# A change to a kernel

A Trainium2 kernel in raw Bass. Each change is traced through the code before it is run; then its result is given, and at the end why.

## The inputs

From the reference program:

~~~python
kernel_name = 'mk_adj_resnorm_d2_adj_r2_8d173a'
~~~

The reference program's inputs, by name, type and shape:

~~~text
x: float32 [64, 128, 256]
adj: int32 [128, 128]
L0_gnn_W_heads: float32 [4, 256, 256]
L0_gnn_a_heads: float32 [4, 512]
L0_gnn_W_out: float32 [1024, 256]
L0_gnn_a_out: float32 [512]
L0_gnn_w1: float32 [256, 256]
L0_gnn_b1: float32 [256]
L0_gnn_w2: float32 [256, 256]
L0_gnn_b2: float32 [256]
L0_gnn_ln_gamma: float32 [256]
L0_gnn_ln_beta: float32 [256]
L1_gnn_Wq: float32 [256, 256]
L1_gnn_bq: float32 [256]
L1_gnn_Wk: float32 [256, 256]
L1_gnn_bk: float32 [256]
L1_gnn_Wv: float32 [256, 256]
L1_gnn_bv: float32 [256]
L1_gnn_Wo: float32 [256, 256]
L1_gnn_bo: float32 [256]
~~~

## The kernel

This version passes the check below. Parts that the changes do not touch are left out, as marked.

~~~python
from contextlib import ExitStack
import concourse.bass as bass
from concourse import mybir
F32 = mybir.dt.float32
F32R = mybir.dt.float32r
BF16 = mybir.dt.bfloat16
I32 = mybir.dt.int32
ALU = mybir.AluOpType
ACT = mybir.ActivationFunctionType
AX = mybir.AxisListType.X
P = 128
F = 256
KC = F // P
G = 2
HA = 4
O1 = HA * F
K1 = O1 // P
HM = 8
DH = F // HM
RT = P // DH
OB = HM // RT
MASKED = -1e11
SLOPE = 0.01
EPS = 1e-5
LAGS = {"X": 0, "A": 1, "B": 2, "D": 3, "C": 4, "E": 5}
LOW = 32
# ... lines 27 to 33 stand in the diff
    ("x1_t", "b7", "D", "x1_t_low"), ("add2_scores", "b4", "B", "leaky2"), ("qk_probs_t_1", "d0", "C", "qk_pt_ready_1"),
    ("q", "b5", "D", "q_ready"), ("mha_t", "b6", "C", "mha_t_low"), ("f_t", "b4", "X", "f_t_low"),
    ("k", "b7", "D", "k_ready"), ("p2_t", "b5", "B", "p2_t_ready"), ("gat_1", "d0", "A", "gat_ready_1"),
    ("gat2", "b4", "B", "gat2_ready"),
]
PLACE = {product: place for product, place, _, _ in PRODUCTS}
class Count:
    def __init__(self, base, step=0, turn=None):
        self.base, self.step, self.turn = base, step, turn
    def first(self, n):
        return self.turn is None and self.base == n
    def plus(self, n):
        return Count(self.base + n, self.step, self.turn)
    def times(self, n):
        return Count(self.base * n, self.step * n, self.turn)
    def half(self):
        return Count(self.base // 2, self.step // 2, self.turn)
    def value(self):
        return self.base if self.turn is None else self.turn * self.step + self.base
def build(nc, x, xT, adj, W_heads, W_headsT, a_heads, W_out, W_outT, a_out, w1, b1, w2, b2, ln_gamma, ln_beta,
          WqT, bq, WkT, bk, WvT, bv, WoT, bo, eye, pick, pick2, out):
    NB = x.shape[0]
    NG = NB // G
# ... lines 57 to 61 left out
    with ExitStack() as ctx:
        def sb(name, shape, dt=F32):
            return ctx.enter_context(nc.sbuf_tensor(name, shape, dt))
# ... lines 65 to 81 left out
        pick2_r = sb("pick2_r", [4, 2, P], F32R)
        ones_r = sb("ones_r", [P, P], F32R)
        colsum = sb("colsum", [P, F + 2])
# ... lines 85 to 95 stand in the diff
        x_t = parts("x_t", [P, KC, G, P])
        f_t = sb("f_t", [LOW + 2 * HA, G, P], F32R)
        add_p = sb("add_p", [P, HA, G, P])
# ... lines 99 to 104 left out
        gat_g = sb("gat_g", [P, G, O1])
        gat_gp = parts("gat_gp", [P, G, K1, P])
# ... lines 107 to 117 left out
        y2 = shared[:, 1024:2048].rearrange("p (a b n) -> p a b n", a=2, b=G)
        gat2_gp = parts("gat2_gp", [P, KC, G, P])
        hid = sb("hid", [P, KC, G, P])
        hid_p = parts("hid_p", [P, KC, G, P])
# ... lines 122 to 135 left out
        q_s = sb("q_s", [P, OB, G, P])
        k_s = sb("k_s", [P, OB, G, P])
        v_s = sb("v_s", [P, G, HM, DH])
        qk_p = sb("qk_p", [P, RT, OB, G, P])
        qk_max = sb("qk_max", [P, RT, OB * G])
        qk_pt = sb("qk_pt", [P, RT, OB, G, P])
        qk_sum = sb("qk_sum", [P, RT, OB * G])
        qk_rec = sb("qk_rec", [P, RT, OB * G])
        mha_t = parts("mha_t", [P, KC, G, P])
        stats2 = sb("stats2", [P, G, 6])
# ... lines 146 to 151 stand in the diff
        stage_s = qk_pt[:].rearrange("p a b c d -> p (a b c d)")
        stage_s2 = out_s[:].rearrange("p a b c -> p (a b c)")
        stage_wt = gat_g[:].rearrange("p b n -> p (b n)").rearrange("p (h oc c) -> p h oc c", h=HA, oc=KC)
        stage_wot = qk_p[:].rearrange("p a b c d -> p (a b c d)").rearrange("p (oc k) -> p oc k", oc=KC)
        ones = y[:, 0, 0:P]
        pick_f = add_p[0:LOW + 2 * HA].rearrange("p h b m -> p (h b) m")
# ... lines 158 to 161 left out
        small_w = [(w1, w1_w), (w2, w2_w), (WqT, wq_w), (WkT, wk_w), (WvT, wv_w), (WoT, wp_w)]
# ... lines 163 to 169 left out
        for name in ("b4", "b5", "b6", "b7"):
            bank[name] = ctx.enter_context(nc.psum_tensor(name, [P, 512], F32))
        def at(product):
            return bank[PLACE[product]]
        by_name = {}
        def sems(names):
            new = {n: ctx.enter_context(nc.semaphore(n)) for n in names.split()}
            by_name.update(new)
            return new
        pe_done = sems("ffn1_done f_t_done qk_scores_done_0 qk_scores_done_1 ffn2_done add_scores_done_0 "
# ... lines 180 to 196 stand in the diff
        prepared = sems("heads_t_landed heads_landed masks_landed out_landed small_landed pool_constants head_scores "
                        "head_scores_copied wf_high wf_parts idents_ready mask_ready wh_high wh_low out_scores "
                        "out_scores_copied wo_high wo_parts ones_ready sums_done b1_ready small_high small_low")
        def flat(t, names):
            return t.rearrange(f"p {names} -> p ({names})")
        block = ctx.enter_context(nc.Block())
        def iterations(eng, body):
            def one(it):
                g = {s: it.plus(-lag) for s, lag in LAGS.items()}
                live = {s for s, c in g.items() if it.turn is not None or 0 <= c.base < NG}
                body(g, live, it)
# ... lines 208 to 215 left out
        def _(sp):
            sp.dma_start(stage_wt, W_headsT).then_inc(prepared["heads_t_landed"], 16)
            for kc in range(KC):
                sp.dma_start(stage_w.rearrange("p (k h o) -> p k h o", k=KC, h=HA)[:, kc],
                             W_heads.rearrange("h (k p) o -> k p h o", k=KC)[kc]).then_inc(prepared["heads_landed"], 16)
            def body(g, live, it):
                if it.first(1):
                    sp.dma_start(stage_wot, W_outT).then_inc(prepared["out_landed"], 16)
                    sp.dma_start(stage_wo[:, :, 0:F], W_out.rearrange("(k p) n -> p k n", p=P))\
                        .then_inc(prepared["out_landed"], 16)
                if it.first(2):
# ... lines 227 to 236 stand in the diff
                    if g["X"].base >= 2:
                        sp.wait_ge(dve_done["x_t_low"], g["X"].plus(-1).value())
                    sp.dma_start(x_in[:, par], xT[:, g["X"].value()]).then_inc(x_landed[par], 16)
                if "B" in live:
                    par = g["B"].base % 2
                    if g["B"].base >= 2:
                        sp.wait_ge(pool_done["xb_ready"], g["B"].plus(-1).value())
# ... lines 244 to 250 stand in the diff
                sp.wait_ge(stored[par], 16 * (NG // 2))
        @block.tensor
        def _(pe):
            def read(product, it):
                ring = [p for p in PRODUCTS if p[1] == PLACE[product]]
                here = [p[0] for p in ring].index(product)
                for back in range(1, 8 * len(ring)):
                    _, _, stage, last_read = ring[(here - back) % len(ring)]
                    before = it.plus((here - back) // len(ring) - LAGS[stage])
                    if it.turn is not None or 0 <= before.base < NG:
                        return by_name[last_read], before.plus(1).value()
# ... lines 262 to 279 left out
            def body(g, live, it):
                X, A, B, D, C, E = [stage in live for stage in "XABDCE"]
                n_x, n_a, n_b, n_d, n_c, n_e = [g[stage].plus(1).value() for stage in "XABDCE"]
# ... lines 283 to 285 left out
                if it.first(2):
                    pe.wait_ge(prepared["wo_parts"], 1)
                    pe.wait_ge(dve_done["gat_ready_0"], 1)
# ... lines 289 to 301 left out
                if A:
                    pe.wait_ge(dve_done["f_t_low"], n_a)
# ... lines 304 to 316 left out
                if C:
                    pe.wait_ge(act_done["q_ready"], n_c)
                    pe.wait_ge(act_done["k_ready"], n_c)
# ... lines 320 to 335 left out
                if E:
                    pe.wait_ge(*read("proj", it))
                    ps = at("proj")
                    pe.wait_ge(act_done["mha_t_high"], n_e)
                    pe.wait_ge(dve_done["mha_t_low"], n_e)
# ... lines 341 to 344 left out
                if D:
                    pe.wait_ge(*read("ffn1", it))
                    ps = at("ffn1")
                    pe.wait_ge(act_done["gat2_high"], n_d)
                    pe.wait_ge(dve_done["gat2_low"], n_d)
                    for fc in range(KC):
                        mm = split_product(ps[:, fc * F:(fc + 1) * F],
                                           chunks(w1_w, lambda t, k: t[:, k, fc * P:(fc + 1) * P]),
                                           chunks(gat2_gp, lambda t, k: t[:, k].rearrange("p b n -> p (b n)")))
                    mm.then_inc(pe_done["ffn1_done"], 1)
# ... lines 355 to 361 stand in the diff
                    mm.then_inc(pe_done[f"wh2_done_{b}"], 1)
                if B:
                    wh2_product(0)
                if C:
# ... lines 366 to 370 left out
                    mm.then_inc(pe_done["v_done"], 1)
                if D:
                    pe.wait_ge(*read("ffn2", it))
                    ps = at("ffn2")
                    pe.wait_ge(dve_done["hid_low"], n_d)
# ... lines 376 to 402 left out
                if A:
                    pe.wait_ge(dve_done["add_norm"], n_a)
# ... lines 405 to 412 left out
                def qk_probs_transposed(half):
                    pe.wait_ge(*read(f"qk_probs_t_{half}", it))
                    ps = at(f"qk_probs_t_{half}")
                    pe.wait_ge(pool_done[f"qk_norm_{half}"], n_c)
# ... lines 417 to 423 left out
                if B:
                    pe.wait_ge(*read("f2_t", it))
                    ps = at("f2_t")
                    pe.wait_ge(dve_done["f2_low"], n_b)
# ... lines 428 to 430 left out
                def gat_product(b):
                    pe.wait_ge(act_done["wh_ready_1"], n_a)
                    pe.wait_ge(act_done["p_t_ready_1"], n_a)
# ... lines 434 to 449 left out
                if D:
                    pe.wait_ge(*read("x1_t", it))
                    ps = at("x1_t")
                    pe.wait_ge(dve_done["x1_ready"], n_d)
# ... lines 454 to 458 left out
                if B:
                    pe.wait_ge(*read("add2_scores", it))
                    ps = at("add2_scores")
                    pe.wait_ge(dve_done["f2_t_ready"], n_b)
# ... lines 463 to 471 left out
                def qk_product(name, w):
                    pe.wait_ge(act_done["x1_t_high"], n_d)
                    pe.wait_ge(dve_done["x1_t_low"], n_d)
                    pe.wait_ge(*read(name, it))
                    ps = at(name)
                    for ob in range(OB):
                        mm = split_product(ps[:, ob * F:(ob + 1) * F],
                                           chunks(w, lambda t, k: t[:, k, ob * P:(ob + 1) * P]),
                                           chunks(x1_t, lambda t, k: t[:, k].rearrange("p b n -> p (b n)")))
                    mm.then_inc(pe_done[f"{name}_done"], 1)
                if D:
                    qk_product("q", wq_w)
                if C:
# ... lines 485 to 491 stand in the diff
                            for r in range(RT):
                                mm = pe.matmul(ps[r * DH:(r + 1) * DH, c:c + P], v_s[:, b, ob * RT + r, :],
                                               qk_pt[:, r, ob, b, :], start=True, stop=True)
                    mm.then_inc(pe_done["mha_t_done"], 1)
                if X:
                    pe.wait_ge(*read("f_t", it))
                    ps = at("f_t")
                    pe.wait_ge(act_done["x_t_high"], n_x)
                    pe.wait_ge(dve_done["x_t_low"], n_x)
# ... lines 501 to 505 left out
                if B:
                    pe.wait_ge(*read("p2_t", it))
                    ps = at("p2_t")
                    pe.wait_ge(dve_done["add2_norm"], n_b)
# ... lines 510 to 514 left out
                if B:
                    pe.wait_ge(*read("gat2", it))
                    ps = at("gat2")
                    pe.wait_ge(act_done["p2_t_ready"], n_b)
# ... lines 519 to 526 left out
        def _(act):
            act.dma_start(a_cols[:], a_heads).then_inc(prepared["heads_t_landed"], 16)
            act.dma_start(adj_s[:], adj).then_inc(prepared["masks_landed"], 16)
            act.dma_start(ident[:], eye).then_inc(prepared["masks_landed"], 16)
            act.dma_start(pick_f, pick).then_inc(prepared["masks_landed"], 16)
# ... lines 532 to 539 stand in the diff
                    for hp in range(HA // 2):
# ... lines 541 to 561 stand in the diff
                    a.then_inc(act_done[f"wh_ready_{b}"], 1)
                if it.first(1):
                    act.wait_ge(prepared["wh_low"], 1)
                if it.first(2):
                    act.wait_ge(prepared["small_landed"], small_all)
                    for i, (_, pair) in enumerate(small_w):
                        act.activation(pair[0][:], small_stage(i), ACT.Copy).then_inc(prepared["small_high"], 1)
                if A:
                    wh_copy(0)
                    wh_copy(1)
                if A:
                    for hp in range(2):
                        act.wait_ge(pe_done[f"p_t_done_{hp}"], n_a)
# ... lines 575 to 577 left out
                def qk_probs_copy(half):
                    act.wait_ge(pe_done[f"qk_probs_t_done_{half}"], n_c)
                    act.activation(qk_pt[:, 2 * half:2 * half + 2].rearrange("p r o b m -> p (r o b m)"),
                                   at(f"qk_probs_t_{half}")[:], ACT.Copy).then_inc(act_done[f"qk_pt_ready_{half}"], 1)
                if C:
                    qk_probs_copy(0)
                if X:
                    par = g["X"].base % 2
                    act.wait_ge(x_landed[par], g["X"].half().plus(1).times(16).value())
                    act.activation(x_t[0][:].rearrange("p k b n -> p (k b n)"), x_in[:, par], ACT.Copy)\
                        .then_inc(act_done["x_t_high"], 1)
                if it.first(0):
                    act.wait_ge(prepared["masks_landed"], 16 * 4)
                    act.activation(ident_r[:], ident[:], ACT.Copy).then_inc(prepared["idents_ready"], 1)
# ... lines 592 to 598 stand in the diff
                if D:
                    act.wait_ge(pe_done["x1_t_done"], n_d)
                    act.activation(x1_t[0][:].rearrange("p k b n -> p (k b n)"), at("x1_t")[:], ACT.Copy)\
                        .then_inc(act_done["x1_t_high"], 1)
                if B:
                    act.wait_ge(pe_done["add2_scores_done"], n_b)
                    act.activation(flat(add2_p[:], "b m"), at("add2_scores")[:, 0:G * P], ACT.Copy, scale=SLOPE)\
                        .then_inc(act_done["slope2"], 1)
                if A:
                    act.wait_ge(pe_done["gat_done_0"], n_a)
                    act.activation(gat_e[:, 0, :], at("gat_0")[:], ACT.Exp, bias=-1.0).then_inc(act_done["gat_exp_0"], 1)
                if it.first(1):
                    act.wait_ge(prepared["out_scores_copied"], 1)
                    act.activation(wo_w[0][:], stage_wo, ACT.Copy).then_inc(prepared["wo_high"], 1)
                if C:
                    qk_probs_copy(1)
                if B:
# ... lines 616 to 621 stand in the diff
                        a = act.activation(dst[:, ob].rearrange("p b n -> p (b n)"), at(name)[:, ob * F:(ob + 1) * F],
                                           ACT.Identity, bias=bias[:, ob:ob + 1])
                    a.then_inc(act_done[f"{name}_ready"], 1)
                if D:
# ... lines 626 to 639 stand in the diff
                        .then_inc(act_done["p2_t_ready"], 1)
                if A:
                    act.wait_ge(pe_done["gat_done_1"], n_a)
                    act.activation(gat_e[:, 1, :], at("gat_1")[:], ACT.Exp, bias=-1.0).then_inc(act_done["gat_exp_1"], 1)
                if B:
                    act.wait_ge(pe_done["gat2_done"], n_b)
                    act.activation(gat2_e.rearrange("p k b n -> p (k b n)"), at("gat2")[:], ACT.Exp,
                                   bias=-1.0).then_inc(act_done["gat2_exp"], 1)
                if B:
                    act.wait_ge(dve_done["gat2_ready"], n_b)
                    act.activation(gat2_gp[0][:], gat2_g, ACT.Copy).then_inc(act_done["gat2_high"], 1)
            iterations(act, body)
        @block.gpsimd
        def _(pool):
            pool.memset(stage_f[:], 0.0).then_inc(prepared["pool_constants"], 1)
# ... lines 655 to 664 stand in the diff
                pool.wait_ge(vare_ready, n)
                pool.tensor_tensor(rstd[:], vare[:], power[:], ALU.pow).then_inc(rstd_ready, 1)
            def body(g, live, it):
                A, D, C, E = ("A" in live), ("D" in live), ("C" in live), ("E" in live)
                n_a, n_d, n_c, n_e = [g[stage].plus(1).value() for stage in "ADCE"]
                if it.first(2):
                    for i, (_, pair) in enumerate(small_w):
                        pool.wait_ge(prepared["small_high"], i + 1)
                        pool.tensor_tensor(pair[1][:], small_stage(i), pair[0][:].bitcast(F32), ALU.subtract)\
                            .then_inc(prepared["small_low"], 1)
                def qk_normalise(half):
                    pool.wait_ge(act_done[f"qk_exp_{half}"], n_c)
                    pool.wait_ge(dve_done[f"qk_rec_ready_{half}"], n_c)
                    t = qk_p[:, 2 * half:2 * half + 2].rearrange("p r o b m -> p (r o b) m")
                    rec = flat(qk_rec[:, 2 * half:2 * half + 2], "r j")
                    pool.tensor_tensor(t, t, rec.unsqueeze(2).broadcast_to([P, 2 * OB * G, P]), ALU.mult)\
                        .then_inc(pool_done[f"qk_norm_{half}"], 1)
                if D:
                    par = g["D"].base % 2
                    pool.wait_ge(xres_landed[par], g["D"].half().plus(1).times(16).value())
                    for b in range(G):
                        p = pool.tensor_tensor(xb[:, b], x_res[:, par, b], beta_r[:], ALU.add)
                    p.then_inc(pool_done["xb_ready"], 1)
                    inverse_deviation(mv[:, :, 1], vare, dve_done["y_mv"], pool_done["vare_ready"], rstd, pool_done["rstd_ready"], n_d)
                if C:
                    qk_normalise(0)
                if D:
                    inverse_deviation(mv1[:, :, 1], vare1, dve_done["y1_mv"], pool_done["vare1_ready"], rstd1,
                                      pool_done["rstd1_ready"], n_d)
                if C:
                    qk_normalise(1)
                if D:
                    par = g["D"].base % 2
                    pool.wait_ge(dve_done["x1_ready"], n_d)
                    for b in range(G):
                        p = pool.tensor_tensor(x1b[:, par, b], x1[:, b], bo_r[:], ALU.add)
                    p.then_inc(pool_done["x1b_ready"], 1)
# ... lines 702 to 717 stand in the diff
                dve.tensor_copy(stage_f[:, :, c:c + 2 * HA].rearrange("p k (t h) -> p k h t", h=HA), scores)\
                    .then_inc(prepared["head_scores_copied"], 1)
            dve.wait_ge(prepared["head_scores_copied"], 2)
            dve.tensor_copy(wf_w[0][:], stage_f[:]).then_inc(prepared["wf_high"], 1)
            dve.wait_ge(prepared["wf_high"], 1)
            dve.tensor_tensor(wf_w[1][:], stage_f[:], wf_w[0][:].bitcast(F32), ALU.subtract)\
                .then_inc(prepared["wf_parts"], 1)
            dve.wait_ge(prepared["masks_landed"], 16 * 4)
            dve.tensor_scalar(mask4[:], adj_s[:].unsqueeze(1).broadcast_to([P, 4, P]), 0, MASKED, ALU.is_le, ALU.mult)\
                .then_inc(prepared["mask_ready"], 1)
            def row_stats(src, stats, ready):
# ... lines 729 to 731 left out
            def mean_variance(mv, stats, ready):
                for b in range(G):
                    d = dve.bn_aggr(mv[:, b], stats[:, b])
                d.then_inc(ready, 1)
            def body(g, live, it):
                X, A, B, D, C, E = [stage in live for stage in "XABDCE"]
                n_x, n_a, n_b, n_d, n_c, n_e = [g[stage].plus(1).value() for stage in "XABDCE"]
                if it.first(1):
                    dve.wait_ge(prepared["idents_ready"], 3)
                if it.first(2):
# ... lines 742 to 746 left out
                    dve.tensor_tensor(b1_c[:], b1_c[:], bank["d1"][:, 512:512 + KC], ALU.subtract).then_inc(prepared["b1_ready"], 1)
                    dve.wait_ge(prepared["b1_ready"], 1)
                if A:
                    for hp in range(HA // 2):
                        dve.wait_ge(act_done[f"slope_{hp}"], n_a)
# ... lines 752 to 754 left out
                if A:
                    dve.wait_ge(dve_done["leaky_1"], n_a)
                    p3 = add_p[:].rearrange("p h b m -> p (h b) m")
                    dve.tensor_reduce(add_max[:], p3, AX, ALU.max).then_inc(dve_done["add_max_ready"], 1)
                if A:
                    p3 = add_p[:].rearrange("p h b m -> p (h b) m")
                    dve.wait_ge(dve_done["add_max_ready"], n_a)
                    dve.tensor_tensor(p3, p3, add_max[:].unsqueeze(2).broadcast_to([P, HA * G, P]), ALU.subtract)\
                        .then_inc(dve_done["add_sub"], 1)
                def qk_less_max(half):
                    dve.wait_ge(pe_done[f"qk_scores_done_{half}"], n_c)
# ... lines 766 to 768 left out
                    dve.wait_ge(dve_done[f"qk_max_{half}"], n_c)
                    dve.tensor_tensor(qk_p[:, 2 * half:2 * half + 2].rearrange("p r o b m -> p (r o b) m"), s3,
                                      mx.unsqueeze(2).broadcast_to([P, 2 * OB * G, P]), ALU.subtract)\
                        .then_inc(dve_done[f"qk_sub_{half}"], 1)
                if C:
                    qk_less_max(0)
                if E:
                    par = g["E"].base % 2
                    dve.wait_ge(pe_done["proj_done"], n_e)
                    dve.wait_ge(pool_done["x1b_ready"], n_e)
                    dve.tensor_tensor(y2[:, par], at("proj")[:].rearrange("p (b n) -> p b n", b=G), x1b[:, par],
                                      ALU.add).then_inc(dve_done["y2_ready"], 1)
# ... lines 781 to 800 stand in the diff
                    dve.wait_ge(pe_done["ffn2_done"], n_d)
                    dve.tensor_tensor(y[:], at("ffn2")[:].rearrange("p (b n) -> p b n", b=G),
                                      b2_r[:].unsqueeze(1).broadcast_to([P, G, F]), ALU.add).then_inc(dve_done["y_ready"], 1)
                    dve.wait_ge(dve_done["y_ready"], n_d)
                    row_stats(y, stats, dve_done["y_stats"])
                    dve.wait_ge(dve_done["y_stats"], n_d)
                if A:
                    dve.wait_ge(dve_done["add_sum_ready"], n_a)
                    dve.reciprocal(add_rec[:], add_sum[:]).then_inc(dve_done["add_rec_ready"], 1)
                if D:
                    mean_variance(mv, stats, dve_done["y_mv"])
                if A:
                    dve.wait_ge(dve_done["add_rec_ready"], n_a)
                    dve.tensor_tensor(p3, p3, add_rec[:].unsqueeze(2).broadcast_to([P, HA * G, P]), ALU.mult)\
                        .then_inc(dve_done["add_norm"], 1)
                def wh2_values(b):
                    dve.wait_ge(pe_done[f"wh2_done_{b}"], n_b)
# ... lines 818 to 821 left out
                def qk_sums(half):
                    dve.wait_ge(act_done[f"qk_exp_{half}"], n_c)
                    t = qk_p[:, 2 * half:2 * half + 2].rearrange("p r o b m -> p (r o b) m")
                    dve.tensor_reduce(flat(qk_sum[:, 2 * half:2 * half + 2], "r j"), t, AX, ALU.add)\
                        .then_inc(dve_done[f"qk_sum_ready_{half}"], 1)
                    dve.wait_ge(dve_done[f"qk_sum_ready_{half}"], n_c)
                    dve.reciprocal(flat(qk_rec[:, 2 * half:2 * half + 2], "r j"), flat(qk_sum[:, 2 * half:2 * half + 2], "r j"))\
                        .then_inc(dve_done[f"qk_rec_ready_{half}"], 1)
                if C:
                    qk_sums(0)
                if D:
                    dve.wait_ge(pool_done["rstd_ready"], n_d)
                    for b in range(G):
                        d = dve.scalar_tensor_tensor(out=y[:, b], in0=y[:, b], scalar=mv[:, b, 0:1], in1=gamma_r[:],
                                                     op0=ALU.subtract, op1=ALU.mult)
                    d.then_inc(dve_done["y_scaled"], 1)
                    dve.wait_ge(dve_done["y_scaled"], n_d)
                    for b in range(G):
                        d = dve.scalar_tensor_tensor(out=y[:, b], in0=y[:, b], scalar=rstd[:, b:b + 1], in1=xb[:, b],
                                                     op0=ALU.mult, op1=ALU.add)
                    d.then_inc(dve_done["y_added"], 1)
                    dve.wait_ge(dve_done["y_added"], n_d)
                    row_stats(y, stats1, dve_done["y1_stats"])
                    dve.wait_ge(dve_done["y1_stats"], n_d)
                if B:
# ... lines 847 to 864 stand in the diff
                        d = dve.tensor_scalar(x1[:, b], y[:, b], mv1[:, b, 0:1], rstd1[:, b:b + 1],
                                              ALU.subtract, ALU.mult)
                    d.then_inc(dve_done["x1_ready"], 1)
                if B:
                    dve.wait_ge(pe_done["f2_t_done"], n_b)
                    dve.tensor_copy(flat(f2_t[:], "b n"), at("f2_t")[0:4, 0:G * P]).then_inc(dve_done["f2_t_ready"], 1)
                if D:
                    dve.wait_ge(act_done["x1_t_high"], n_d)
                    dve.tensor_tensor(flat(x1_t[1][:], "k b n"), at("x1_t")[:], flat(x1_t[0][:], "k b n").bitcast(F32),
                                      ALU.subtract).then_inc(dve_done["x1_t_low"], 1)
                if X:
                    dve.wait_ge(act_done["x_t_high"], n_x)
                    dve.tensor_tensor(flat(x_t[1][:], "k b n"), x_in[:, g["X"].base % 2], flat(x_t[0][:], "k b n").bitcast(F32),
                                      ALU.subtract).then_inc(dve_done["x_t_low"], 1)
                if B:
                    dve.wait_ge(act_done["slope2"], n_b)
                    p2 = flat(add2_p[:], "b m")
                    dve.tensor_tensor(p2, at("add2_scores")[:, 0:G * P], p2, ALU.max).then_inc(dve_done["leaky2"], 1)
                    dve.wait_ge(dve_done["leaky2"], n_b)
                    dve.tensor_reduce(add2_max[:], add2_p[:], AX, ALU.max).then_inc(dve_done["add2_max_ready"], 1)
# ... lines 885 to 906 stand in the diff
                    dve.wait_ge(prepared["out_scores"], 1)
                    dve.tensor_copy(stage_wo[:, :, F:F + 2], bank["b5"][:, 0:2 * K1].rearrange("p (k t) -> p k t", k=K1))\
                        .then_inc(prepared["out_scores_copied"], 1)
                    dve.wait_ge(prepared["wo_high"], 1)
                    dve.tensor_tensor(wo_w[1][:], stage_wo, wo_w[0][:].bitcast(F32), ALU.subtract)\
                        .then_inc(prepared["wo_parts"], 1)
                if B:
                    dve.wait_ge(act_done["add2_exp"], n_b)
                    dve.tensor_reduce(add2_sum[:], add2_p[:], AX, ALU.add).then_inc(dve_done["add2_sum_ready"], 1)
                    dve.wait_ge(dve_done["add2_sum_ready"], n_b)
                    dve.reciprocal(add2_rec[:], add2_sum[:]).then_inc(dve_done["add2_rec_ready"], 1)
                    dve.wait_ge(dve_done["add2_rec_ready"], n_b)
                    dve.tensor_tensor(add2_p[:], add2_p[:], add2_rec[:].unsqueeze(2).broadcast_to([P, G, P]),
                                      ALU.mult).then_inc(dve_done["add2_norm"], 1)
                if X:
                    dve.wait_ge(act_done["f_t_high"], n_x)
                    low = flat(f_t[LOW:LOW + 2 * HA], "b n")
                    dve.tensor_tensor(low, at("f_t")[LOW:LOW + 2 * HA, 0:G * P], low.bitcast(F32), ALU.subtract)\
# ... lines 925 to 934 stand in the diff
                                             in1=at("gat2")[:], op0=ALU.min, op1=ALU.max).then_inc(dve_done["gat2_ready"], 1)
                if B:
                    dve.wait_ge(act_done["gat2_high"], n_b)
                    dve.tensor_tensor(flat(gat2_gp[1][:], "k b n"), flat(gat2_g, "k b n"),
                                      flat(gat2_gp[0][:], "k b n").bitcast(F32), ALU.subtract).then_inc(dve_done["gat2_low"], 1)
            iterations(dve, body)
def kernel(x, adj, L0_gnn_W_heads, L0_gnn_a_heads, L0_gnn_W_out, L0_gnn_a_out, L0_gnn_w1, L0_gnn_b1, L0_gnn_w2,
           L0_gnn_b2, L0_gnn_ln_gamma, L0_gnn_ln_beta, L1_gnn_Wq, L1_gnn_bq, L1_gnn_Wk, L1_gnn_bk, L1_gnn_Wv,
           L1_gnn_bv, L1_gnn_Wo, L1_gnn_bo):
    import numpy as np
# ... lines 945 to 952 left out
    def columns(v):
        return np.asarray(v).reshape(-1, P).T
    x_t = np.asarray(x).reshape(-1, G, P, KC, P).transpose(4, 0, 3, 1, 2).reshape(P, -1, KC * G * P)
    w_heads_t = np.asarray(L0_gnn_W_heads).reshape(HA, F, KC, P).transpose(3, 0, 2, 1)
    arrays = {
        "x": x, "xT": x_t, "adj": adj, "W_heads": L0_gnn_W_heads, "W_headsT": w_heads_t,
        "a_heads": np.asarray(L0_gnn_a_heads).reshape(HA, 2, KC, P).transpose(3, 0, 2, 1), "W_out": L0_gnn_W_out,
        "W_outT": np.asarray(L0_gnn_W_out).reshape(K1 * P, KC, P).transpose(2, 1, 0),
# ... lines 961 to 967 stand in the diff
    feeds, args = {}, {}
    for name, a in arrays.items():
        a = np.ascontiguousarray(a)
        feeds[f"in_{name}"] = a
        args[name] = nc.dram_tensor(f"in_{name}", a.shape, mybir.dt.from_np(a.dtype), kind="ExternalInput").ap()
    out = nc.dram_tensor("out_x", tuple(np.shape(x)), F32, kind="ExternalOutput").ap()
    build(nc, out=out, **args)
    return run_bass_kernel_spmd(nc, [feeds], core_ids=[0]).results[0]["out_x"]
~~~

## The check

Each version is built for the chip and then run in the instruction-level simulator with its race detector on. The run must end, and the outputs must be finite and agree with the reference within bounds. A version can fail by a data race, a semaphore race, a deadlock, NaN or inf, wrong values, a read of memory that it has not written, or a refusal by the build. The simulator fills memory that was never written with NaN and refuses most reads of bytes that still belong to an earlier tile. The race detector takes semaphore waits and drains, with what follows from them, as order. Queue order serves between TensorE's matmuls and transposes, except in the row-tile case below; on another engine it does not order a compute instruction's write after an earlier compute instruction's read, whatever the distance. It also counts as data races, when nothing orders them, two engines on one PSUM bank and 32-partition quadrant, reads included; two matmuls from different row tiles of one tiling mode into one bank and quadrant; and two Pool instructions in which different Q7 cores both read or both write the same 16 partitions, the cores being counted from each operand's start partition. A wait on an engine's compute instruction covers its earlier compute instructions. Most reads of SBUF or PSUM bytes last written under another tensor's name are refused, padding included.

## Change 1, to the kernel above

~~~diff
--- before.py
+++ after.py
@@ -27,7 +27,7 @@
 PRODUCTS = [
     ("add_scores_0", "b5", "A", "leaky_0"), ("add_scores_1", "b6", "A", "leaky_1"),
     ("qk_scores_0", "d0", "C", "qk_sub_0"), ("qk_scores_1", "d1", "C", "qk_sub_1"), ("proj", "b4", "E", "y2_ready"),
-    ("ffn1", "b7", "D", "hid_ready"), ("wh2_0", "b5", "B", "wh2_ready_0"), ("v", "b6", "C", "v_ready"),
+    ("ffn1", "b7", "D", "hid_high"), ("wh2_0", "b5", "B", "wh2_ready_0"), ("v", "b6", "C", "v_ready"),
     ("ffn2", "b4", "D", "y_ready"), ("wh2_1", "b7", "B", "wh2_ready_1"), ("wh_0", "d0", "A", "wh_ready_0"),
     ("wh_1", "d1", "A", "wh_ready_1"), ("p_t_0", "b5", "A", "p_t_ready_0"), ("p_t_1", "b6", "A", "p_t_ready_1"),
     ("qk_probs_t_0", "d0", "C", "qk_pt_ready_0"), ("f2_t", "b4", "B", "f2_t_ready"), ("gat_0", "d1", "A", "gat_ready_0"),
@@ -85,11 +85,11 @@
         gamma_r = sb("gamma_r", [P, F])
         beta_r = sb("beta_r", [P, F])
         b2_r = sb("b2_r", [P, F])
-        bv_r = sb("bv_r", [P, F])
         bo_r = sb("bo_r", [P, F])
         b1_c = sb("b1_c", [P, KC])
         bq_c = sb("bq_c", [P, OB])
         bk_c = sb("bk_c", [P, OB])
+        bv_c = sb("bv_c", [P, OB])
         eps = sb("eps", [P, G])
         power = sb("power", [P, G])
         x_in = sb("x_in", [P, 2, KC * G * P])
@@ -146,6 +146,9 @@
         mv2 = sb("mv2", [P, 2, G, 2])
         vare2 = sb("vare2", [P, G])
         rstd2 = sb("rstd2", [P, G])
+        zero = sb("zero", [P, G])
+        minus_mean2 = sb("minus_mean2", [P, G])
+        shift2 = sb("shift2", [P, G])
         out_s = sb("out_s", [P, 2, G, F])
         stage_w = wh[:].rearrange("p b n -> p (b n)")
         stage_wo = shared[:].rearrange("p (k n) -> p k n", k=K1)
@@ -180,17 +183,18 @@
                     "add_scores_done_1 wh2_done_0 wh2_done_1 wh_done_0 wh_done_1 f2_t_done add2_scores_done "
                     "p2_t_done qk_probs_t_done_0 qk_probs_t_done_1 p_t_done_0 p_t_done_1 x1_t_done gat2_done "
                     "gat_done_0 gat_done_1 q_done k_done mha_t_done v_done proj_done")
-        act_done = sems("x_t_high hid_ready f_t_high qk_exp_0 qk_exp_1 add_exp wh_ready_0 wh_ready_1 add2_exp "
+        act_done = sems("x_t_high hid_ready hid_high f_t_high qk_exp_0 qk_exp_1 add_exp wh_ready_0 wh_ready_1 add2_exp "
                      "p2_t_ready qk_pt_ready_0 qk_pt_ready_1 p_t_ready_0 p_t_ready_1 x1_t_high gat2_exp gat2_high "
-                     "slope_0 slope_1 slope2 gat_exp_0 gat_exp_1 q_ready k_ready mha_t_high")
-        dve_done = sems("x_t_low hid_high hid_low f_t_low qk_max_0 qk_max_1 qk_sub_0 qk_sub_1 y_ready y_stats y_mv "
+                     "slope_0 slope_1 slope2 gat_exp_0 gat_exp_1 q_ready k_ready mha_t_high v_ready gat_high_0 out_ready")
+        dve_done = sems("x_t_low hid_low f_t_low qk_max_0 qk_max_1 qk_sub_0 qk_sub_1 y_ready y_stats y_mv "
                      "leaky_0 leaky_1 add_max_ready add_sub y_scaled y_added y1_stats y1_mv wh2_ready_0 wh2_ready_1 "
                      "f2_high f2_low add_sum_ready add_rec_ready add_norm x1_ready f2_t_ready leaky2 "
                      "add2_max_ready add2_sub add2_sum_ready add2_rec_ready add2_norm x1_t_low gat2_ready "
-                     "gat2_low qk_sum_ready_0 qk_sum_ready_1 qk_rec_ready_0 qk_rec_ready_1 gat_ready_0 gat_ready_1 gat_high_0 "
-                     "gat_high_1 mha_t_low v_ready y2_ready y2_stats y2_mv out_ready")
-        pool_done = sems("xb_ready vare_ready rstd_ready vare1_ready rstd1_ready vare2_ready rstd2_ready x1b_ready "
+                     "gat2_low qk_sum_ready_0 qk_sum_ready_1 qk_rec_ready_0 qk_rec_ready_1 gat_ready_0 gat_ready_1 "
+                     "gat_high_1 mha_t_low y2_ready y2_stats y2_mv")
+        pool_done = sems("xb_ready vare_ready rstd_ready vare1_ready rstd1_ready vare2_ready rstd2_ready shift2_ready minus_mean2 x1b_ready "
                       "gat_low_0 gat_low_1 qk_norm_0 qk_norm_1")
+        gat_high = [act_done["gat_high_0"], dve_done["gat_high_1"]]
         x_landed = [ctx.enter_context(nc.semaphore(f"x_landed_{i}")) for i in range(2)]
         xres_landed = [ctx.enter_context(nc.semaphore(f"xres_landed_{i}")) for i in range(2)]
         stored = [ctx.enter_context(nc.semaphore(f"stored_{i}")) for i in range(2)]
@@ -227,10 +231,10 @@
                     for i, (w, _) in enumerate(small_w):
                         sp.dma_start(small_stage(i), w.rearrange("(k p) n -> p k n", p=P))\
                             .then_inc(prepared["small_landed"], 16)
-                    for dst, src in ((gamma_r, ln_gamma), (beta_r, ln_beta), (b2_r, b2), (bv_r, bv), (bo_r, bo)):
+                    for dst, src in ((gamma_r, ln_gamma), (beta_r, ln_beta), (b2_r, b2), (bo_r, bo)):
                         sp.dma_start(dst[:], src.rearrange("(a o) -> a o", a=1).broadcast_to([P, F]))\
                             .then_inc(prepared["small_landed"], 16)
-                    for dst, src in ((b1_c, b1), (bq_c, bq), (bk_c, bk)):
+                    for dst, src in ((b1_c, b1), (bq_c, bq), (bk_c, bk), (bv_c, bv)):
                         sp.dma_start(dst[:], src).then_inc(prepared["small_landed"], 16)
                 if "X" in live:
                     par = g["X"].base % 2
@@ -244,7 +248,7 @@
                     sp.dma_start(x_res[:, par], x_groups[:, g["B"].value()]).then_inc(xres_landed[par], 16)
                 if "E" in live:
                     par = g["E"].base % 2
-                    sp.wait_ge(dve_done["out_ready"], g["E"].plus(1).value())
+                    sp.wait_ge(act_done["out_ready"], g["E"].plus(1).value())
                     sp.dma_start(out_groups[:, g["E"].value()], out_s[:, par]).then_inc(stored[par], 16)
             iterations(sp, body)
             for par in range(2):
@@ -355,7 +359,7 @@
                 def wh2_product(b):
                     pe.wait_ge(*read(f"wh2_{b}", it))
                     ps = at(f"wh2_{b}")
-                    pe.wait_ge(dve_done[f"gat_high_{b}"], n_b)
+                    pe.wait_ge(gat_high[b], n_b)
                     pe.wait_ge(pool_done[f"gat_low_{b}"], n_b)
                     mm = split_product(ps[:, 0:F + 2], [[t[:, b, k, :] for k in range(K1)] for t in gat_gp],
                                        [[t[:, k, :] for k in range(K1)] for t in wo_w])
@@ -485,7 +489,7 @@
                     pe.wait_ge(*read("mha_t", it))
                     ps = at("mha_t")
                     pe.wait_ge(act_done["qk_pt_ready_1"], n_c)
-                    pe.wait_ge(dve_done["v_ready"], n_c)
+                    pe.wait_ge(act_done["v_ready"], n_c)
                     for ob in range(OB):
                         for b in range(G):
                             c = (ob * G + b) * P
@@ -532,8 +536,8 @@
             act.dma_start(pick2_f[:], pick2).then_inc(prepared["masks_landed"], 16)
             act.dma_start(ao_cols[:], a_out).then_inc(prepared["out_landed"], 16)
             def body(g, live, it):
-                X, A, B, D, C = [stage in live for stage in "XABDC"]
-                n_x, n_a, n_b, n_d, n_c = [g[stage].plus(1).value() for stage in "XABDC"]
+                X, A, B, D, C, E = [stage in live for stage in "XABDCE"]
+                n_x, n_a, n_b, n_d, n_c, n_e = [g[stage].plus(1).value() for stage in "XABDCE"]
                 if it.first(3):
                     act.wait_ge(prepared["b1_ready"], 1)
                 if A:
@@ -541,21 +545,31 @@
                         act.wait_ge(pe_done[f"add_scores_done_{hp}"], n_a)
                         act.activation(flat(add_p[:, 2 * hp:2 * hp + 2], "h b m"), at(f"add_scores_{hp}")[:], ACT.Copy,
                                        scale=SLOPE).then_inc(act_done[f"slope_{hp}"], 1)
+                if A:
+                    act.wait_ge(dve_done["add_sub"], n_a)
+                    t = add_p[:].rearrange("p h b m -> p (h b m)")
+                    act.activation(t, t, ACT.Exp).then_inc(act_done["add_exp"], 1)
                 if D:
                     act.wait_ge(pe_done["ffn1_done"], n_d)
                     for fc in range(KC):
                         a = act.activation(hid[:, fc].rearrange("p b n -> p (b n)"), at("ffn1")[:, fc * F:(fc + 1) * F],
                                            ACT.Relu, bias=b1_c[:, fc:fc + 1])
                     a.then_inc(act_done["hid_ready"], 1)
-                if A:
-                    act.wait_ge(dve_done["add_sub"], n_a)
-                    t = add_p[:].rearrange("p h b m -> p (h b m)")
-                    act.activation(t, t, ACT.Exp).then_inc(act_done["add_exp"], 1)
-                if C:
-                    for half in range(2):
-                        act.wait_ge(dve_done[f"qk_sub_{half}"], n_c)
-                        t = qk_p[:, 2 * half:2 * half + 2].rearrange("p r o b m -> p (r o b m)")
-                        act.activation(t, t, ACT.Exp, scale=float(DH) ** -0.5).then_inc(act_done[f"qk_exp_{half}"], 1)
+                    for fc in range(KC):
+                        a = act.activation(hid_p[0][:, fc].rearrange("p b n -> p (b n)"), at("ffn1")[:, fc * F:(fc + 1) * F],
+                                           ACT.Relu, bias=b1_c[:, fc:fc + 1])
+                    a.then_inc(act_done["hid_high"], 1)
+                def qk_exp(half):
+                    act.wait_ge(dve_done[f"qk_sub_{half}"], n_c)
+                    t = qk_p[:, 2 * half:2 * half + 2].rearrange("p r o b m -> p (r o b m)")
+                    act.activation(t, t, ACT.Exp, scale=float(DH) ** -0.5).then_inc(act_done[f"qk_exp_{half}"], 1)
+                if C:
+                    qk_exp(0)
+                if C:
+                    act.wait_ge(pe_done["v_done"], n_c)
+                    act.activation(v_s[:].rearrange("p b h d -> p (b h d)"), at("v")[:], ACT.Copy)\
+                        .then_inc(act_done["v_ready"], 1)
+                    qk_exp(1)
                 def wh_copy(b):
                     act.wait_ge(pe_done[f"wh_done_{b}"], n_a)
                     a = act.activation(wh[:, b, :], at(f"wh_{b}")[:], ACT.Copy, bias=1.0)
@@ -592,7 +606,7 @@
                     act.activation(ident_b[:], ident[:], ACT.Copy).then_inc(prepared["idents_ready"], 1)
                     act.activation(pick_r[:], pick_f, ACT.Copy).then_inc(prepared["idents_ready"], 1)
                     act.activation(pick2_r[:], pick2_f[:], ACT.Copy).then_inc(prepared["idents_ready"], 1)
-                    act.wait_ge(prepared["pool_constants"], 4)
+                    act.wait_ge(prepared["pool_constants"], 5)
                     act.activation(ones_r[:], ones, ACT.Copy).then_inc(prepared["idents_ready"], 1)
                     act.wait_ge(prepared["heads_landed"], 16 * KC)
                     act.activation(flat(wh_w[0][:], "k n"), stage_w, ACT.Copy).then_inc(prepared["wh_high"], 1)
@@ -616,6 +630,9 @@
                     act.wait_ge(dve_done["add2_sub"], n_b)
                     t = add2_p[:].rearrange("p b m -> p (b m)")
                     act.activation(t, t, ACT.Exp).then_inc(act_done["add2_exp"], 1)
+                if A:
+                    act.wait_ge(dve_done["gat_ready_0"], n_a)
+                    act.activation(flat(gat_gp[0][:, 0], "k n"), gat_g[:, 0], ACT.Copy).then_inc(act_done["gat_high_0"], 1)
                 def add_bias(name, dst, bias):
                     act.wait_ge(pe_done[f"{name}_done"], n_d)
                     for ob in range(OB):
@@ -626,14 +643,25 @@
                     add_bias("q", q_s, bq_c)
                 if C:
                     act.wait_ge(pe_done["mha_t_done"], n_c)
-                    act.activation(mha_t[0][:].rearrange("p k b n -> p (k b n)"), at("mha_t")[:], ACT.Copy)\
-                        .then_inc(act_done["mha_t_high"], 1)
+                    for ob in range(OB):
+                        a = act.activation(mha_t[0][:, ob].rearrange("p b n -> p (b n)"), at("mha_t")[:, ob * F:(ob + 1) * F],
+                                           ACT.Identity, bias=bv_c[:, ob:ob + 1])
+                    a.then_inc(act_done["mha_t_high"], 1)
                 if X:
                     act.wait_ge(pe_done["f_t_done"], n_x)
                     act.activation(f_t[:].rearrange("p b n -> p (b n)"), at("f_t")[0:LOW + 2 * HA, 0:G * P], ACT.Copy)\
                         .then_inc(act_done["f_t_high"], 1)
                 if D:
                     add_bias("k", k_s, bk_c)
+                if E:
+                    par = g["E"].base % 2
+                    act.wait_ge(pool_done["shift2_ready"], n_e)
+                    if g["E"].base >= 2:
+                        act.wait_ge(stored[par], g["E"].half().times(16).value())
+                    for b in range(G):
+                        a = act.activation(out_s[:, par, b], y2[:, par, b], ACT.Identity, bias=shift2[:, b:b + 1],
+                                           scale=rstd2[:, b:b + 1])
+                    a.then_inc(act_done["out_ready"], 1)
                 if B:
                     act.wait_ge(pe_done["p2_t_done"], n_b)
                     act.activation(add2_pt[:].rearrange("p b n -> p (b n)"), at("p2_t")[:, 0:G * P], ACT.Copy)\
@@ -655,10 +683,11 @@
             pool.memset(ones, 1.0).then_inc(prepared["pool_constants"], 1)
             pool.memset(power[:], -0.5).then_inc(prepared["pool_constants"], 1)
             pool.memset(eps[:], EPS).then_inc(prepared["pool_constants"], 1)
+            pool.memset(zero[:], 0.0).then_inc(prepared["pool_constants"], 1)
             pool.wait_ge(prepared["wh_high"], 1)
             pool.tensor_tensor(flat(wh_w[1][:], "k n"), stage_w, flat(wh_w[0][:], "k n").bitcast(F32), ALU.subtract)\
                 .then_inc(prepared["wh_low"], 1)
-            pool.wait_ge(prepared["pool_constants"], 4)
+            pool.wait_ge(prepared["pool_constants"], 5)
             def inverse_deviation(var, vare, var_ready, vare_ready, rstd, rstd_ready, n):
                 pool.wait_ge(var_ready, n)
                 pool.tensor_tensor(vare[:], var, eps[:], ALU.add).then_inc(vare_ready, 1)
@@ -702,16 +731,21 @@
                 if E:
                     inverse_deviation(mv2[:, g["E"].base % 2, :, 1], vare2, dve_done["y2_mv"], pool_done["vare2_ready"],
                                       rstd2, pool_done["rstd2_ready"], n_e)
-                if A:
-                    for b in range(G):
-                        pool.wait_ge(dve_done[f"gat_high_{b}"], n_a)
+                    pool.tensor_tensor(minus_mean2[:], zero[:], mv2[:, g["E"].base % 2, :, 0], ALU.subtract)\
+                        .then_inc(pool_done["minus_mean2"], 1)
+                    pool.wait_ge(pool_done["minus_mean2"], n_e)
+                    pool.wait_ge(pool_done["rstd2_ready"], n_e)
+                    pool.tensor_tensor(shift2[:], minus_mean2[:], rstd2[:], ALU.mult).then_inc(pool_done["shift2_ready"], 1)
+                if A:
+                    for b in range(G):
+                        pool.wait_ge(gat_high[b], n_a)
                         pool.tensor_tensor(gat_gp[1][:, b].rearrange("p k n -> p (k n)"), gat_g[:, b, :],
                                            gat_gp[0][:, b].rearrange("p k n -> p (k n)").bitcast(F32), ALU.subtract)\
                             .then_inc(pool_done[f"gat_low_{b}"], 1)
             iterations(pool, body)
         @block.vector
         def _(dve):
-            dve.wait_ge(prepared["pool_constants"], 4)
+            dve.wait_ge(prepared["pool_constants"], 5)
             dve.wait_ge(prepared["head_scores"], 1)
             scores = bank["b7"][:, 0:KC * HA * 2].rearrange("p (k h t) -> p k h t", k=KC, h=HA)
             for c in (0, LOW):
@@ -781,20 +815,13 @@
                     dve.wait_ge(dve_done["y2_ready"], n_e)
                     row_stats(y2[:, par], stats2, dve_done["y2_stats"])
                 if D:
-                    dve.wait_ge(act_done["hid_ready"], n_d)
-                    dve.tensor_copy(hid_p[0][:], hid[:]).then_inc(dve_done["hid_high"], 1)
-                    dve.wait_ge(dve_done["hid_high"], n_d)
+                    dve.wait_ge(act_done["hid_high"], n_d)
                     dve.tensor_tensor(flat(hid_p[1][:], "k b n"), flat(hid[:], "k b n"),
                                       flat(hid_p[0][:], "k b n").bitcast(F32), ALU.subtract).then_inc(dve_done["hid_low"], 1)
                 if A:
                     dve.wait_ge(act_done["add_exp"], n_a)
                     p3 = add_p[:].rearrange("p h b m -> p (h b) m")
                     dve.tensor_reduce(add_sum[:], p3, AX, ALU.add).then_inc(dve_done["add_sum_ready"], 1)
-                if C:
-                    dve.wait_ge(pe_done["v_done"], n_c)
-                    dve.tensor_tensor(v_s[:], at("v")[:].rearrange("p (b h d) -> p b h d", b=G, h=HM),
-                                      bv_r[:].rearrange("p (h d) -> p h d", h=HM).unsqueeze(1)
-                                      .broadcast_to([P, G, HM, DH]), ALU.add).then_inc(dve_done["v_ready"], 1)
                 if C:
                     qk_less_max(1)
                 if D:
@@ -847,18 +874,18 @@
                     wh2_values(1)
                 if D:
                     mean_variance(mv1, stats1, dve_done["y1_mv"])
-                if E:
-                    dve.wait_ge(dve_done["y2_stats"], n_e)
-                if C:
-                    qk_sums(1)
-                if E:
-                    mean_variance(mv2[:, g["E"].base % 2], stats2, dve_done["y2_mv"])
                 if B:
                     dve.wait_ge(dve_done["wh2_ready_1"], n_b)
                     dve.tensor_copy(f2[:, :, 0:2].bitcast(F32R), wh2[:, :, F:F + 2]).then_inc(dve_done["f2_high"], 1)
                     dve.wait_ge(dve_done["f2_high"], n_b)
                     dve.tensor_tensor(f2[:, :, 2:4], wh2[:, :, F:F + 2], f2[:, :, 0:2], ALU.subtract)\
                         .then_inc(dve_done["f2_low"], 1)
+                if E:
+                    dve.wait_ge(dve_done["y2_stats"], n_e)
+                if C:
+                    qk_sums(1)
+                if E:
+                    mean_variance(mv2[:, g["E"].base % 2], stats2, dve_done["y2_mv"])
                 if D:
                     dve.wait_ge(pool_done["rstd1_ready"], n_d)
                     for b in range(G):
@@ -885,22 +912,10 @@
                     dve.wait_ge(dve_done["add2_max_ready"], n_b)
                     dve.tensor_tensor(add2_p[:], add2_p[:], add2_max[:].unsqueeze(2).broadcast_to([P, G, P]),
                                       ALU.subtract).then_inc(dve_done["add2_sub"], 1)
-                if E:
-                    par = g["E"].base % 2
-                    dve.wait_ge(pool_done["rstd2_ready"], n_e)
-                    if g["E"].base >= 2:
-                        dve.wait_ge(stored[par], g["E"].half().times(16).value())
-                    for b in range(G):
-                        d = dve.tensor_scalar(out_s[:, par, b], y2[:, par, b], mv2[:, par, b, 0:1], rstd2[:, b:b + 1],
-                                              ALU.subtract, ALU.mult)
-                    d.then_inc(dve_done["out_ready"], 1)
                 def gat(b):
                     dve.wait_ge(act_done[f"gat_exp_{b}"], n_a)
                     dve.scalar_tensor_tensor(out=gat_g[:, b], in0=gat_e[:, b], scalar=1.0, in1=at(f"gat_{b}")[:],
                                              op0=ALU.min, op1=ALU.max).then_inc(dve_done[f"gat_ready_{b}"], 1)
-                    dve.wait_ge(dve_done[f"gat_ready_{b}"], n_a)
-                    dve.tensor_copy(flat(gat_gp[0][:, b], "k n"), gat_g[:, b])\
-                        .then_inc(dve_done[f"gat_high_{b}"], 1)
                 if A:
                     gat(0)
                 if it.first(1):
@@ -925,10 +940,15 @@
                         .then_inc(dve_done["f_t_low"], 1)
                 if C:
                     dve.wait_ge(act_done["mha_t_high"], n_c)
-                    dve.tensor_tensor(flat(mha_t[1][:], "k b n"), at("mha_t")[:], flat(mha_t[0][:], "k b n").bitcast(F32),
-                                      ALU.subtract).then_inc(dve_done["mha_t_low"], 1)
+                    for ob in range(OB):
+                        d = dve.scalar_tensor_tensor(out=flat(mha_t[1][:, ob], "b n"), in0=at("mha_t")[:, ob * F:(ob + 1) * F],
+                                                     scalar=bv_c[:, ob:ob + 1], in1=flat(mha_t[0][:, ob], "b n").bitcast(F32),
+                                                     op0=ALU.add, op1=ALU.subtract)
+                    d.then_inc(dve_done["mha_t_low"], 1)
                 if A:
                     gat(1)
+                    dve.wait_ge(dve_done["gat_ready_1"], n_a)
+                    dve.tensor_copy(flat(gat_gp[0][:, 1], "k n"), gat_g[:, 1]).then_inc(dve_done["gat_high_1"], 1)
                 if B:
                     dve.wait_ge(act_done["gat2_exp"], n_b)
                     dve.scalar_tensor_tensor(out=flat(gat2_g, "k b n"), in0=flat(gat2_e, "k b n"), scalar=1.0,
@@ -961,7 +981,7 @@
         "a_out": np.asarray(L0_gnn_a_out).reshape(2, KC, P).transpose(2, 1, 0), "w1": L0_gnn_w1, "b1": columns(L0_gnn_b1), "w2": L0_gnn_w2, "b2": L0_gnn_b2,
         "ln_gamma": L0_gnn_ln_gamma, "ln_beta": L0_gnn_ln_beta,
         "WqT": np.asarray(L1_gnn_Wq).T, "bq": columns(L1_gnn_bq), "WkT": np.asarray(L1_gnn_Wk).T, "bk": columns(L1_gnn_bk),
-        "WvT": np.asarray(L1_gnn_Wv).T, "bv": L1_gnn_bv, "WoT": np.asarray(L1_gnn_Wo).T, "bo": L1_gnn_bo,
+        "WvT": np.asarray(L1_gnn_Wv).T, "bv": columns(L1_gnn_bv), "WoT": np.asarray(L1_gnn_Wo).T, "bo": L1_gnn_bo,
         "eye": np.eye(P, dtype=np.float32), "pick": pick, "pick2": pick2,
     }
     nc = bacc.Bacc("TRN2", target_bir_lowering=False, num_devices=1)
~~~

### Trace

1. Hunks in order.
 - PRODUCTS: ffn1 (bank b7) is now released by `hid_high`.
 - Buffers: `bv_r` becomes `bv_c` [P, 2]; `zero`, `minus_mean2` and `shift2`, each [P, 2], are added.
 - Semaphores: `hid_high`, `v_ready`, `gat_high_0` and `out_ready` move to ACT; `shift2_ready` and `minus_mean2` are added on Pool.
 - SP: the small loads change from 5+3 to 4+4, and the store waits on ACT.
 - PE: the waits for `gat_high` and `v_ready` change owner.
 - ACT: `add_exp` moves up; `hid_p[0]`, the v copy, gat high 0, the biased `mha_t[0]` and the final `out_s` are added.
 - Pool: the memset of `zero`, a constant count of 5, `minus_mean2` and `shift2`.
 - DVE: the hid copy, v add, output and gat copy 0 leave; f2 moves up; `mha_t[1]` takes the bias.
 - Host: `bv` goes through `columns`.

2. FFN hidden. Is `hid` complete when DVE subtracts? ACT writes `hid`, then `hid_p[0]`, and only then increments `hid_high`. DVE's wait on that covers the earlier ACT writes. Reuse of `hid`, `hid_p[0]` and b7: the next `ffn1_done` follows the previous ffn2 on PE, and ffn2 waits on `hid_low`. The Trainium skill says MATMULs start and complete in program order, so this closes.

3. Value bias. The original adds bv to v before the product. Each probability row is normalised by `qk_normalise`, so adding bv after the product is equal algebraically. Output partition r*32+d of block ob is feature ob*128+r*32+d, and `columns(bv)` puts exactly that at [p, ob]. The low part is (ps+bv)−high, by `op0=ALU.add, op1=ALU.subtract`. One PSUM tensor input and one SBUF tensor are legal for DVE.

4. Landing of `bv_c`. The number of small DMAs was 6+5+3=14 and is 6+4+4=14, so the unseen `small_all` stays consistent. ACT waits on it at iteration 2, long before C first runs at 4. DVE inherits the order through `mha_t_high`.

5. v copy. ACT waits on `v_done`, then writes `v_s`. The previous reader, mha_t on PE, is earlier in PE order than this v. Bank b6 is released by name through `by_name`, so p_t_1 now waits on ACT's `v_ready`. The order `qk_exp(0)`, v, `qk_exp(1)` needs `qk_sub_1`, which DVE reaches after `hid_high` and `add_exp`, both earlier on ACT. No cycle arises.

6. Constants. The memset of `zero` stands before `pool.wait_ge(prepared["wh_high"], 1)`, so ACT's wait for 5 before `wh_high` can be met. Pool's and DVE's waits on this semaphore change from 4 to 5 in the diff too; any further wait on it would be in omitted lines and is not judged.

7. gat high 0. ACT waits on `gat_ready_0`, which follows `gat_done_0`, which follows wh2_0 of the same iteration on PE; that product was the last reader of `gat_gp[0][:, 0]`. Rewriting `gat_g[:, 0]` needs the next gat_0, after a wh2_0 that waited on `gat_low_0`, and Pool's subtraction follows `gat_high[0]`. The slot is safe.

8. Output, first hazard: y2 slots. ACT reads `y2[:, par]` in iteration it−2 and DVE rewrites it at it. In it−1, stage C is always live when E is live at it (it−1−4 = it−5), and DVE's `qk_sums` waits on `qk_exp_0` of it−1, which follows that output on ACT. This is ordered, and so is `mv2`, since the output waits on `shift2_ready`, after Pool's reading of the mean.

9. Output, second hazard: single-slot `rstd2` and `shift2`. ACT reads both in the output of group e, at iteration e+5. Pool rewrites both at iteration e+6. Which wait puts Pool after ACT?
 - Middle trip: Pool runs `qk_normalise(0)` before its E block, waiting on `act_done["qk_exp_0"]` of the current iteration. ACT issues that exp after the previous iteration's output, so the order exists.
 - First trips: E starts at 5, with C live for NG groups from iteration 4, so the same wait serves until C ends.
 - Last trip: e = NG−1 at iteration NG+4. C's index is NG, so C is not live, and D, B, A and X are dead too. Pool's only incoming wait is `dve_done["y2_mv"]`.

10. Following `y2_mv` back in that last trip. DVE's E work waits on `proj_done`, on Pool's `x1b_ready` and on its own semaphores. PE's proj waits on `read("proj", it)`. Going back round bank b4, gat2, add2_scores, f_t, f2_t and ffn2 are dead in iteration NG+3, which leaves proj's own `y2_ready` from DVE. It then waits on `mha_t_high` and `mha_t_low` from iteration NG+3.

11. Does `mha_t_high` cover the output of iteration NG+3? ACT's order there is C's `mha_t_high` first, then X (dead), then k bias (D's index NG, dead), then the E output. The output comes after, so it is not covered. DVE's later waits on ACT, such as `gat_exp_1`, `gat2_exp` and `gat2_high`, belong to A and B, dead there. SP alone waits on that `out_ready`, and no compute engine waits on the store except ACT.

12. So Pool's `pool.tensor_tensor(rstd[:], vare[:], power[:], ALU.pow)` for group NG−1 writes `rstd2` with no order after ACT's `scale=rstd2[:, b:b + 1]` read for group NG−2. The write of `shift2` has the same gap against `bias=shift2[...]`. Before the change DVE made this read itself, and the later `y2_mv` covered it; the move to ACT removed that. With `stored` counted as NG//2 per parity, NG is even and at least 2, so group NG−2 exists.

13. Pool's own reuse of `minus_mean2`: its write at e follows a wait on `vare2_ready` for n_e, a later Pool instruction than the old reader, so this closes. `shift2` itself waits on both of its inputs.

14. Remaining: moving f2 above `qk_sums(1)` needs only `wh2_ready_1`. ACT's output waits on Pool, whose preceding needs (`x1_ready`, `qk_rec_ready_1`, `y2_mv`) depend on ACT work already issued. No deadlock shows. Space falls slightly.

15. Weighing: arithmetic, operands and progress hold. The expected failure is an unordered write after read on `rstd2` (then `shift2`) in the last iteration between Pool and ACT. It rests on missing order rather than timing, so the detector should report a data race; only an unseen barrier in the loop helper would prevent it.

Verdict before the run: it fails with a data race (chance of passing: 7 in 100).

### Result

The version failed with a data race.

~~~text
RaceCondition: Single-core race (core 0)
WRITE(rstd2) without proper synchronization with prior op READ(rstd2) which is Activation instruction #1136, but this WRITE is only synchronized with Activation instructions through #1135.
Prior Instruction I-4145 : ACT Activation wait:S[stored_0]>=240 out=[dt.float32@out_s_set:[[1024, 128], [1, 256]]] in=[dt.float32@shared_set+1024:[[2064, 128], [1, 256]], dt.float32@shift2_set:[[2, 128], [1, 1]], dt.float32@rstd2_set:[[2, 128], [1, 1]], 0] func=ActivationFunctionType.Identity 
Current Instruction I-4515 :  PL TensorTensor wait:S[vare2_ready]>=32 out=[dt.float32@rstd2_set:[[2, 128], [1, 2]]] in=[dt.float32@vare2_set:[[2, 128], [1, 2]], dt.float32@power_set:[[2, 128], [1, 2]]] op=AluOpType.pow  update:S[rstd2_ready]++1
~~~

## Trying a fix

Step 12 holds: `stored_0>=240` marks the Activation read of `rstd2` for group 30, `vare2_ready>=32` the Pool write for group 31, the last. Pool needs a wait on the previous `out_ready` before its E work; that covers `shift2` as well.

~~~diff
--- before.py
+++ after.py
@@ -730,4 +730,6 @@
                     p.then_inc(pool_done["x1b_ready"], 1)
                 if E:
+                    if not g["E"].first(0):
+                        pool.wait_ge(act_done["out_ready"], g["E"].value())
                     inverse_deviation(mv2[:, g["E"].base % 2, :, 1], vare2, dve_done["y2_mv"], pool_done["vare2_ready"],
                                       rstd2, pool_done["rstd2_ready"], n_e)
~~~

`out_ready` rises once per group, after both reads, so count e puts Pool's writes of `rstd2` and `shift2` for group e after ACT's reads for e−1. The awaited output needs only the previous trip's `shift2_ready`, so no cycle arises, and the next increment follows this wait through `shift2_ready`. `y2` and `mv2` are ordered through stage C, which is live in the trip between a slot's read and its rewriting. A numerical fault or an omitted line remains possible, but neither is indicated. Chance of passing: 91 in 100.

The patched version passed the check.

The run confirms the order on `rstd2`; the patched version was not run on a chip. The patch cures the fault. It also holds back the `vare2` add, an overlap given up in the last iteration; earlier ones had that order. Parity slots for `rstd2` and `shift2` would serve too, through the stage C order of step 8; that was not run. "needs only the previous trip's `shift2_ready`" is false: from group 2 on, the output also waits on `stored[par]`, which adds no cycle.

## Why change 1 failed

The deciding rule is from the message and the check: a write needs an order, from waits or drains and what follows from them, after another engine's read of the same bytes. Before the change, DVE's own program order put that read ahead of the signal Pool waits on. The Trainium skill, on its page "Trainium Architecture — The Big Picture", calls unsynchronised concurrent access by independent engines a real hazard, so a chip has the race too; no run on a chip shows whether its output would be wrong.

The trace in hindsight. The forecast was right, by the true cause. Steps 9 to 12 decide it; step 11's finding that `mha_t_high` precedes the output matches #1135 against #1136, with NG = 32.

One false detail: step 10 goes back round b4 as "gat2, add2_scores, f_t", but the list gives gat2, f_t, add2_scores. All three are dead there, so the end is unchanged.

The message settles step 15's doubt over an unseen barrier: none orders this pair. Step 12's second hazard, on `shift2`, was not reported; the patched version's wait covers it. Step 7 rests partly on left-out lines for the call of `gat_product` and its increment of `gat_done_0`, though its definition stands after `wh2_product(0)`, and step 4 on the unseen `small_all`.

To carry over. When a read of a reused buffer moves to another engine in a staged loop, find the wait that orders the next write after it, and retrace it in the first and last iterations, where other stages' waits are missing.
